# A change to a kernel

A Trainium2 kernel in raw Bass. Each change is traced through the code before it is run; then its result is given, and at the end why.

## The inputs

From the reference program:

~~~python
kernel_name = 'mk_decoder_preln_d1_seqx_r4_77c778'
~~~

The reference program's inputs, by name, type and shape:

~~~text
x: float32 [2, 1024, 256]
ctx_1024: float32 [2, 154, 256]
L0_attn_Wq: float32 [256, 256]
L0_attn_bq: float32 [256]
L0_attn_Wk: float32 [256, 256]
L0_attn_bk: float32 [256]
L0_attn_Wv: float32 [256, 256]
L0_attn_bv: float32 [256]
L0_xattn_g1: float32 [256]
L0_xattn_b1: float32 [256]
L0_xattn_g2: float32 [256]
L0_xattn_b2: float32 [256]
L0_xattn_Wq: float32 [256, 512]
L0_xattn_Wkv: float32 [256, 1024]
L0_xattn_Wout: float32 [512, 256]
L0_xattn_bout: float32 [256]
L0_ffn_Wr: float32 [256, 8]
L0_ffn_br: float32 [8]
L0_ffn_W1: float32 [8, 256, 256]
L0_ffn_b1: float32 [8, 256]
L0_ffn_W2: float32 [8, 256, 256]
L0_ffn_b2: float32 [8, 256]
~~~

## The kernel

This version passes the check below. Parts that the changes do not touch are left out, as marked.

~~~python
from contextlib import ExitStack
import concourse.bass as bass
from concourse import mybir
ALU = mybir.AluOpType
ACT = mybir.ActivationFunctionType
AX = mybir.AxisListType.X
F32 = mybir.dt.float32
F32R = mybir.dt.float32r
BF16 = mybir.dt.bfloat16
I32 = mybir.dt.int32
P = 128
B, S, D = 2, 1024, 256
M = 154
CT = 77
H, DH = 8, 64
E = 8
KB = D // P
TB = S // P
T = B * TB
N = B * S
# ... lines 21 to 24 left out
NBLK = H + H // HG
HM = H * M
REC = D + 4
# ... lines 28 to 32 left out
def at(off, n):
    return slice(off, off + n) if isinstance(off, int) else bass.ds(off, n)
def batch_of(t):
    return t // TB if isinstance(t, int) else (t >> 3).with_bounds(min_val=0, max_val=B - 1)
def known_zero(t):
    return isinstance(t, int) and t == 0
def build(nc, x, ctx_in, Wq, bq, Wk, bk, Wv, bv, g1, b1, g2, b2, WqX, Wkv, Wout, bout, Wr, br, W1, fb1, W2, fb2, out):
    X = x.rearrange("b (t p) d -> p (b t) d", p=P)
    OUT = out.rearrange("b s d -> (b s) d")
    slots = nc.dram_tensor("slots", [N, REC], F32)
# ... lines 43 to 45 left out
    with ExitStack() as whole:
        def sem(ctx, name):
            return ctx.enter_context(nc.semaphore(name))
        slab = whole.enter_context(nc.sbuf_tensor("slab", [P, SLAB], mybir.dt.uint8))
        origin = nc.sbuf_base - SLAB
        def lay(start, things):
            made = []
            for name, shape, dt in things:
                n = sizes[dt]
                for k in shape[1:]:
                    n *= k
                start = (start + 31) // 32 * 32
                made.append(nc.alloc_sbuf_tensor_at(name, shape, dt, offset=origin + start))
                start += n
            assert start <= SLAB, (start, SLAB)
            return made, start
        ps = whole.enter_context(nc.psum_tensor("ps", [P, 8, 512], F32))
        (ident, tri, ones, mhalf, tokens, cb, u, Ah, Al), end = lay(0, [
            ("ident", [P, P], F32), ("tri", [P, P], BF16), ("ones", [P, P], BF16), ("mhalf", [P, 4], F32),
            ("tokens", [P, T], I32),
            ("cb", [P, KB], F32),
            ("u", [P, T], F32),
            ("Ah", [P, KB, D], F32R), ("Al", [P, KB, D], F32R)])
        KW_AT = end = (end + 31) // 32 * 32
        (KWh, KWl), end = lay(end, [(f"KW{s}", [P, B * KB * HM], F32R) for s in "hl"])
        VW_AT = end
        (VWh, VWl), end = lay(end, [(f"VW{s}", [P, B * NBLK * D], F32R) for s in "hl"])
        XR_AT = end
        (xr,), end = lay(end, [("xr", [P, T * D], F32)])
        XT_AT = end
        (xhTh, xhTl), end = lay(end, [(f"xhT{s}", [P, B * KB * S], F32R) for s in "hl"])
        V_AT = end
        (Vh, Vl), TEMP = lay(end, [(f"V{s}", [P, T * D], F32R) for s in "hl"])
# ... lines 79 to 84 stand in the diff
        assert end <= VW_AT
        (wqx, wqTh, wqTl, wo, bqb, bkb, wqbk, prod), end = lay(VW_AT, [
            ("wqx", [P, KB, H * DH], F32), ("wqTh", [P, 4, D], F32R), ("wqTl", [P, 4, D], F32R), ("wo", [P, 4, D], F32),
            ("bqb", [P, D], F32), ("bkb", [P, D], F32), ("wqbk", [P, KB], F32), ("prod", [P, 5, D], F32)])
        assert end <= XR_AT
        (wv,), end = lay(V_AT + 14 * ROW, [("wv", [P, KB, D], F32)])
        assert end <= V_AT + T * ROW
        (wqr, wkr, aqh, akh, aql, akl), end = lay(V_AT + (T + 4) * ROW, [
            ("wqr", [P, KB, D], F32), ("wkr", [P, KB, D], F32), ("aqTh", [P, KB, D], F32R), ("akTh", [P, KB, D], F32R),
            ("aqTl", [P, KB, D], F32R), ("akTl", [P, KB, D], F32R)])
        assert end <= TEMP
        (kTh, kTl, vTh, vTl, vremh, vreml, woh, wol, wvh, wvl, xh, bvb, init, g2c, cst, cmv, crs, xst, xmv, xnm, xrs, qk), _ = lay(TEMP, [
# ... lines 97 to 103 left out
        with ExitStack() as ph:
# ... lines 105 to 108 left out
            Q = {n: sem(ph, "a_" + n) for n in names}
            x_in = [sem(ph, f"x_in{c}") for c in range(4)]
# ... lines 111 to 126 left out
            def pieces(q):
# ... lines 128 to 140 left out
                if kind == "kw":
                    _, k, h = q
# ... lines 143 to 155 left out
            def _(sp):
                wkv_in = Wkv.rearrange("(k p) e -> p k e", p=P)
                sp.dma_start(ctx_n[:], ctx_in.rearrange("b (a p) d -> p (b a) d", p=CT)).then_inc(Q["ctx_ld"], 16)
                sp.dma_start(xr3[:, 0:4, :], X[:, 0:4, :]).then_inc(x_in[0], 16)
                sp.dma_start(wqr[:], Wq.rearrange("(k p) e -> p k e", p=P)).then_inc(Q["wq_ld"], 16)
                sp.dma_start(wkr[:], Wk.rearrange("(k p) e -> p k e", p=P)).then_inc(Q["wk_ld"], 16)
                sp.dma_start(bqb[:], row(bq).broadcast_to([P, D])).then_inc(Q["bias_ld"], 16)
                sp.dma_start(bkb[:], row(bk).broadcast_to([P, D])).then_inc(Q["bias_ld"], 16)
                sp.dma_start(wv[:], Wv.rearrange("(k p) e -> p k e", p=P)).then_inc(Q["wv_ld"], 16)
                sp.dma_start(g2c[:, 0:KB], g2.rearrange("(k p) -> p k", p=P), allow_slow_non_contiguous=True).then_inc(Q["g2_ld"], 16)
                sp.dma_start(g2c[:, KB:2 * KB], b2.rearrange("(k p) -> p k", p=P), allow_slow_non_contiguous=True).then_inc(Q["g2_ld"], 16)
                sp.dma_start(wkv[:, :, keys], wkv_in[:, :, keys]).then_inc(Q["wk2_ld"], 16)
                sp.dma_start(wqx[:], WqX.rearrange("(k p) e -> p k e", p=P)).then_inc(Q["wqx_ld"], 16)
                sp.dma_start(wkv[:, :, values], wkv_in[:, :, values]).then_inc(Q["wv2_ld"], 16)
                sp.dma_start(xr3[:, 4:8, :], X[:, 4:8, :]).then_inc(x_in[1], 16)
                sp.dma_start(wo[:], Wout.rearrange("(j p) d -> p j d", p=P)).then_inc(Q["wo_ld"], 16)
                for c in range(2, 4):
                    sp.dma_start(xr3[:, 4 * c:4 * c + 4, :], X[:, 4 * c:4 * c + 4, :]).then_inc(x_in[c], 16)
                sp.dma_start(bvb[:], row(bv).broadcast_to([P, D])).then_inc(Q["bv_ld"], 16)
                sp.wait_ge(Q["init_done"], 2)
                for k in range(N // P):
                    sp.dma_start(slots[k * P:(k + 1) * P, :], init[:]).then_inc(slots_set, 16)
                sp.wait_ge(slots_set, 16 * (N // P))
            @block.gpsimd
            def _(pool):
# ... lines 181 to 212 left out
                def add_bv(c):
# ... lines 214 to 217 left out
                    g.tensor_tensor(xc, xc, bvb[:].rearrange("p (a d) -> p a d", a=1).broadcast_to([P, 4, D]), ALU.add).then_inc(Q["bv_done"], 1)
                for t in range(T):
# ... lines 220 to 229 left out
                    if t == 5:
# ... lines 231 to 233 left out
                        g.iota(init[:, REC - 1:REC].bitcast(I32), pattern=[[0, 1]], base=int(FAR), channel_multiplier=0).then_inc(Q["init_done"], 1)
                        g.iota(tokens[:], pattern=[[P, T]], base=0, channel_multiplier=1).then_inc(Q["iota_done"], 1)
# ... lines 236 to 239 left out
                    g.tensor_scalar(xh[:, t % 2, :], xr3[:, t, :], xnm[:, t:t + 1], xrs[:, t:t + 1], ALU.add, ALU.mult).then_inc(Q["xh_done"], 1)
# ... lines 241 to 244 left out
            def _(act):
                a = nc.scalar.activation
                def split_high(n):
                    ld, hi, raw = splits[n][:3]
                    act.wait_ge(Q[ld], 16)
                    a(hi, raw, ACT.Copy).then_inc(Q["split_hi"], 1)
                for q in items:
# ... lines 252 to 256 left out
                    if q == ("kv", 0):
                        split_high(2)
                        act.wait_ge(Q["dots_done"], 5)
                        for k in range(KB):
                            a(wvh[:, k, D:D + 2], wqbk[:, k:k + 1].broadcast_to([P, 2]), ACT.Copy).then_inc(Q["wcol_hi"], 1)
                    if q == ("T", 3):
                        split_high(3)
                    if kind == "T":
# ... lines 265 to 267 left out
                        a(dst, ps[:, t % 2, 0:D].rearrange("p (k n) -> p k n", k=KB), ACT.Copy).then_inc(Q["xt_hi"], 1)
                    elif kind == "V":
                        act.wait_ge(Q["v_mm"], t + 1)
                        a(Vh[:, t * D:(t + 1) * D], ps[:, 2 + t % 2, 0:D], ACT.Copy).then_inc(Q["v_hi"], 1)
                    else:
                        act.wait_ge(Q["unit_mm"], number[q] + 1)
                        if kind == "cn":
                            act.wait_ge(Q["g2_ld"], 32)
                            a(cnf[:, t, :], ps[:, 4 + number[q] % 4, 0:B * M], ACT.Identity, bias=g2c[:, KB + t:KB + t + 1],
                              scale=g2c[:, t:t + 1]).then_inc(Q["cn_aff"], 1)
                            act.wait_ge(Q["cn_aff"], t + 1)
                        src, hi, lo = pieces(q)
                        a(hi, src, ACT.Copy).then_inc(Q["unit_hi"], 1)
            @block.vector
            def _(dve):
                v = nc.vector
                def x_stats(tiles):
                    for t in tiles:
# ... lines 286 to 289 left out
                        if t % 4 == 3:
# ... lines 291 to 295 left out
                            v.tensor_scalar(xnm[:, 4 * c:t + 1], xmv[:, 4 * c:t + 1, 0], -1.0, None, ALU.mult).then_inc(Q["xvar"], 1)
# ... lines 297 to 312 left out
                for a in range(4):
                    v.tensor_scalar(ctx_n[:, a, :], ctx_n[:, a, :], cmv[:, a, 0:1], crs[:, a:a + 1],
                                    ALU.subtract, ALU.mult).then_inc(Q["cz"], 1)
                dve.wait_ge(Q["bias_ld"], 32)
                for n, (w, bias, to) in enumerate(((wqr[:, 0, :], bkb, wqbk[:, 0:1]), (wqr[:, 1, :], bkb, wqbk[:, 1:2]),
                                                   (wkr[:, 0, :], bqb, cb[:, 0:1]), (wkr[:, 1, :], bqb, cb[:, 1:2]),
                                                   (bqb[:], bkb, qk[:]))):
                    v.tensor_tensor_reduce(prod[:, n, :], w, bias[:], 1.0, 0.0, ALU.mult, ALU.add, to).then_inc(Q["dots_done"], 1)
# ... lines 321 to 349 left out
            def _(pe):
                def product(o, a, b, first=True, last=True):
                    nc.tensor.matmul(o, a[0], b[0], start=first, stop=False)
                    nc.tensor.matmul(o, a[0], b[1], start=False, stop=False)
                    return nc.tensor.matmul(o, a[1], b[0], start=False, stop=last)
                def unit(q):
# ... lines 356 to 392 left out
                    elif kind == "kw":
                        _, k, h = q
# ... lines 395 to 397 left out
                    elif kind == "vw":
                        _, b, j = q
# ... lines 400 to 436 left out
        PSC = D ** -0.5
        P2SC = DH ** -0.5
        with ExitStack() as ph:
            (GTh, GTl, Pr, PTh, PTl, P2, P2r, P2Th, P2Tl, x1s, x2s, rec, zn, xnTh, xnTl, z3, z3T, g1b, b1b, boutb, wr, brb, desc, base, sm, racc, oh, idx), _ = lay(TEMP, [
# ... lines 441 to 460 left out
                ("wr", [P, KB, E], F32),
                ("brb", [P, E], F32),
                ("desc", [P, E], F32),
                ("base", [P, E], F32),
                ("sm", [P, 160], F32),
                ("racc", [P, E], BF16),
                ("oh", [P, E], BF16),
                ("idx", [P, 1], I32)])
# ... lines 469 to 475 stand in the diff
            names = ("par_ld const_c g_mm g_hi g_lo s_mm s_max s_sh s_nb p_done rs_done tp_mm tp_hi tp_lo pv_mm "
                     "x1_done st1_done mv1_done v1_done r1_done z_done zg_done zn_done xb_done zt_mm xn_hi xn_lo "
                     "sim_mm max2 nb2_done exp2 rs2_done p2_done t2_mm t2_hi t2_lo out_mm x2_done st3_done mv3_done "
                     "v3_done r3_done z3_done zt3_mm zt3_sb lg_mm lg_done mx3_done nmx3_done e8_done w8_done wm_done "
                     "oh_done gate_done rg_done cnt_mm far_done pb_done q1_done q2_done slot_done idx_done racc_done "
                     "x2_out scattered idx_read token_set rec_x").split()
            Q = {n: sem(ph, n) for n in names}
            holes = [KW_AT, KW_AT + 4 * B * KB * HM, VW_AT, VW_AT + 4 * B * NBLK * D,
                     XT_AT, XT_AT + 4 * B * KB * S, V_AT, V_AT + 4 * T * D]
            W = {}
            for half in range(2):
                for n in range(2):
                    for part in range(3):
                        hole = holes[4 * half + 2 * n + min(part, 1)]
                        name, dt = f"W{n + 1}{('hi', 'lo', 'raw')[part]}{half}", (F32R, F32R, F32)[part]
                        (W[n, part, half],), _ = lay(hole, [(name, [P, E // 2, KB * D], dt)])
# ... lines 492 to 498 stand in the diff
                shares[s_] = (range(done, done + n_pool), range(done + n_pool, done + n_pool + n_dve))
                done += n_pool + n_dve
            assert done == len(order)
# ... lines 502 to 507 stand in the diff
                return (P2Thz, P2Tlz) if isinstance(t, int) and t == T - 1 else (P2Th, P2Tl)
            def piece(i, part):
                e, n = order[i]
                return W[n, part, e // (E // 2)][:, e % (E // 2), :]
            block = ph.enter_context(nc.Block())
            BIG = ps[:].rearrange("p b n -> p (b n)")
            def bank(i):
# ... lines 515 to 522 stand in the diff
                    slot(s, s % 2)
                with eng.Fori(*LOOP, 2) as s:
                    slot(s, 1)
                    slot(s + 1, 0)
                slot(LOOP[1], 1)
            def pairs(t):
                return t // 2 + 1 if isinstance(t, int) else (t >> 1) + 1
            def live(t):
                return not isinstance(t, int) or 0 <= t < T
            @block.sync
            def _(sp):
                sp.dma_start(g1b[:], row(g1).broadcast_to([P, D])).then_inc(Q["par_ld"], 16)
                sp.dma_start(b1b[:], row(b1).broadcast_to([P, D])).then_inc(Q["par_ld"], 16)
                sp.dma_start(boutb[:], row(bout).broadcast_to([P, D])).then_inc(Q["par_ld"], 16)
                sp.dma_start(wr[:], Wr.rearrange("(k p) e -> p k e", p=P)).then_inc(Q["par_ld"], 16)
# ... lines 538 to 552 stand in the diff
                def mm(o, a, b, first=False, last=False):
                    return nc.tensor.matmul(o, a, b, start=first, stop=last)
                def product(o, a, b, first=True, last=True):
                    mm(o, a[0], b[0], first)
                    mm(o, a[0], b[1])
                    return mm(o, a[1], b[0], False, last)
                def project(t):
                    if not isinstance(t, int) or t >= 2:
                        pe.wait_ge(Q["tp_lo"], 2 * (t - 1))
                    t_even = t if isinstance(t, int) else t.with_bounds(min_val=LOOP[0] + 1, max_val=T - 2)
                    for k in range(KB):
                        for d in range(KB):
                            o = at(batch_of(t) * ((KB - 1) * S) + d * S + t_even * P, 2 * P)
                            last = product(bank(4)[:, k * 2 * P:(k + 1) * 2 * P], (Ah[:, d, k * P:(k + 1) * P], Al[:, d, k * P:(k + 1) * P]),
                                           (xhTh[:, o], xhTl[:, o]), d == 0, d == KB - 1)
                    last.then_inc(Q["g_mm"], 1)
                def p_turn(t):
                    pe.wait_ge(Q["p_done"], t + 1)
                    if isinstance(t, int) and t + 1 >= T:
# ... lines 572 to 574 left out
                    if not isinstance(t, int) or t >= 3:
                        pe.wait_ge(Q["x2_done"], t - 2)
                    for n in range(TB):
                        last = nc.tensor.transpose(BIG[:, (3 * 4 + n) * P:(3 * 4 + n + 1) * P], Pr[:, n * P:(n + 1) * P], ident[:])
# ... lines 579 to 588 stand in the diff
                            h = (n - H) * HG
                            src = p2_of(t)[1][:, h:h + HG, :].rearrange("p h m -> p (h m)")
                            rows = RK
                        last = nc.tensor.transpose(BIG[0:rows, n * P:(n + 1) * P], src, ident[:])
                        if n % 4 == 3 or n == NBLK - 1:
                            last.then_inc(Q["t2_mm"], 1)
                def sim(t):
                    pe.wait_ge(Q["xn_lo"], t + 1)
                    b = batch_of(t)
                    for g in range(3):
                        if g == 2 and (not isinstance(t, int) or t >= 3):
# ... lines 600 to 608 left out
                def z3_turn(t):
# ... lines 610 to 612 left out
                    pe.wait_ge(Q["tp_lo"], 2 * T if isinstance(t, int) and t + 4 > T else 2 * (t + 4))
# ... lines 614 to 628 left out
                def logits(t):
                    if known_zero(t):
                        pe.wait_ge(Q["par_ld"], 80)
                    pe.wait_ge(Q["zt3_sb"], t + 1)
                    for k in range(KB):
                        last = mm(bank(4)[:, 0:E], z3T[:, k * P:(k + 1) * P], wr[:, k, :], k == 0, k == KB - 1)
                    last.then_inc(Q["lg_mm"], 1)
                def scores(t, odd):
                    pe.wait_ge(Q["g_lo"], pairs(t))
                    if not isinstance(t, int) or t >= 3:
                        pe.wait_ge(Q["t2_lo"], 3 * (t - 2) if not isinstance(t, int) or t - 2 <= T else 3 * T)
                    b = batch_of(t)
                    c = slice(odd * P, (odd + 1) * P)
# ... lines 642 to 648 stand in the diff
                    pe.wait_ge(Q["exp2"], 3 * T if isinstance(sim_tile, int) and sim_tile >= T else 3 * sim_tile + 3)
                    mm(bank(7)[:, 0:E], tri[:], oh[:], True, False)
                    mm(bank(7)[:, 0:E], ones[:], racc[:], False, True).then_inc(Q["cnt_mm"], 1)
                def outp(t, blocks):
# ... lines 653 to 655 left out
                    for n in blocks:
                        if n == 0:
                            pe.wait_ge(Q["tp_lo"], 2 * T if isinstance(t, int) and t + 3 > T else 2 * (t + 3))
                        if n % 4 == 0:
                            pe.wait_ge(Q["t2_lo"], 3 * t + n // 4 + 1)
                        rows = P if n < H else RK
# ... lines 662 to 667 left out
                def z_turn(t):
                    pe.wait_ge(Q["zn_done"], t + 1)
                    if not known_zero(t):
                        pe.wait_ge(Q["exp2"], 3 * (t - 1) + 1)
                    for k in range(KB):
                        d = slice(k * P, (k + 1) * P)
                        last = nc.tensor.transpose(bank(5)[:, d], zn[:, d], ident[:])
                    last.then_inc(Q["zt_mm"], 1)
                def slot(s, odd):
# ... lines 677 to 681 left out
                        sim(s - 2)
                    if live(s - 4):
                        z3_turn(s - 4)
                    if live(s - 1):
# ... lines 686 to 692 stand in the diff
                        count(s - 4, s - 2)
                    if live(s - 1):
                        z_turn(s - 1)
                    if odd and live(s + 1):
# ... lines 697 to 703 left out
                slots_of(pe, slot)
                p_turn(T - 1)
                p2_turn(T - 3)
                sim(T - 2)
# ... lines 708 to 715 stand in the diff
                z3_turn(T - 3)
                logits(T - 3)
                count(T - 3, T - 1)
                p2_turn(T - 1)
# ... lines 720 to 728 left out
            def _(act):
                a = nc.scalar.activation
                def p_hi(t):
                    for h in range(2):
                        act.wait_ge(Q["tp_mm"], 2 * t + h + 1)
                        a(PTh[:, h * 512:(h + 1) * 512], bank(3 + h), ACT.Copy).then_inc(Q["tp_hi"], 1)
                def p2_hi(t):
                    for g in range(3):
                        act.wait_ge(Q["t2_mm"], 3 * t + g + 1)
                        rows, n = (P, 512) if g < 2 else (RK, 256)
                        a(p2t_of(t)[0][0:rows, g * 512:g * 512 + n], bank(g)[0:rows, 0:n], ACT.Copy).then_inc(Q["t2_hi"], 1)
                def exp2(t):
                    for g in range(3):
                        act.wait_ge(Q["nb2_done"], 3 * t + g + 1)
                        for n in range(*SIMG[g]):
                            o = (n - SIMG[g][0]) * M
                            last = a(p2_of(t)[0][:, n * M:(n + 1) * M], bank(5 + g)[:, o:o + M], ACT.Exp, bias=nb2[:, n:n + 1], scale=P2SC,
# ... lines 746 to 756 stand in the diff
                        act.wait_ge(Q["gate_done"], t)
                    a(e8, lg, ACT.Exp, bias=nmx3, scale=1.0, accum_out=se).then_inc(Q["e8_done"], 1)
                def exps(t):
                    act.wait_ge(Q["s_nb"], t + 1)
# ... lines 761 to 767 stand in the diff
                def g_hi(t):
                    act.wait_ge(Q["g_mm"], pairs(t))
                    for k in range(KB):
                        last = a(GTh[:, k, :], bank(4)[:, k * 2 * P:(k + 1) * 2 * P], ACT.Identity, bias=cb[:, k:k + 1], scale=1.0)
                    last.then_inc(Q["g_hi"], 1)
                def weights_hi(s):
                    for share in shares[s]:
                        for i in share:
                            e, n = order[i]
                            act.wait_ge(w_ld[n, e // (E // 2)], 16)
                            a(piece(i, 0), piece(i, 2), ACT.Copy).then_inc(w_hi, 1)
                def slot(s, odd):
# ... lines 780 to 789 left out
                    if live(s - 1):
                        xn_hi(s - 1)
                    if odd and live(s + 1):
# ... lines 793 to 805 stand in the diff
                record(T - 3)
                gate(T - 3)
                weights_hi(T + 1)
                p2_hi(T - 1)
                record(T - 2)
                weights_hi(T + 2)
# ... lines 812 to 815 left out
            def _(pool):
                g = nc.gpsimd
                g.memset(racc[:], 0.0).then_inc(Q["const_c"], 1)
                g.iota(q8, pattern=[[1, E]], base=0, channel_multiplier=0, allow_small_or_imprecise_dtypes=True).then_inc(Q["const_c"], 1)
                pool.wait_ge(Q["const_c"], 2)
                g.tensor_scalar(desc[:], q8, -1.0, float(E), ALU.mult, ALU.add).then_inc(Q["const_c"], 1)
                g.tensor_scalar(base[:], q8, float(CAP), 0.0, ALU.mult, ALU.add).then_inc(Q["const_c"], 1)
                last_row = pool.to_reg(N - 1)
                pool.wait_ge(Q["par_ld"], 80)
                def affine(t):
# ... lines 826 to 828 left out
                    g.tensor_tensor(zn[:], zn[:], g1b[:], ALU.mult).then_inc(Q["zg_done"], 1)
                    pool.wait_ge(Q["zg_done"], t + 1)
                    g.tensor_tensor(zn[:], zn[:], b1b[:], ALU.add).then_inc(Q["zn_done"], 1)
                def residual(t):
                    g.tensor_tensor(xr[:, at(t * D, D)], x1s[:], boutb[:], ALU.add).then_inc(Q["xb_done"], 1)
                def norm(t):
                    pool.wait_ge(Q["rs2_done"], t + 1)
# ... lines 836 to 849 stand in the diff
                    g.tensor_tensor(r3_of(t), v3, mhalf[:, 0:1], ALU.pow).then_inc(Q["r3_done"], 1)
                def weights_lo(s):
                    for i in shares[s][0]:
                        pool.wait_ge(w_hi, i + 1)
                        g.tensor_tensor(piece(i, 1), piece(i, 2), piece(i, 0).bitcast(F32), ALU.subtract).then_inc(w_pool, 1)
                def slot(s, odd):
# ... lines 856 to 883 left out
            def _(dve):
                v = nc.vector
                def p_lo(t):
# ... lines 887 to 890 left out
                    v.reciprocal(rs, ssum).then_inc(Q["rs_done"], 1)
                def x2_p2lo(t, p):
                    def p2_lo(g):
                        if live(p):
                            dve.wait_ge(Q["t2_hi"], 3 * p + g + 1)
                            rows, n = (P, 512) if g < 2 else (RK, 256)
                            c = slice(g * 512, g * 512 + n)
                            p2h, p2l = p2t_of(p)
                            v.tensor_tensor(p2l[0:rows, c], bank(g)[0:rows, 0:n], p2h[0:rows, c].bitcast(F32), ALU.subtract).then_inc(Q["t2_lo"], 1)
                    if live(t):
                        dve.wait_ge(Q["out_mm"], t + 1)
                        dve.wait_ge(Q["xb_done"], t + 1)
                        if not known_zero(t):
                            dve.wait_ge(Q["rec_x"], t)
                            dve.wait_ge(Q["z3_done"], t)
                        v.tensor_tensor(x2s[:, 0:D], out_bank(t)[:, 0:D], xr[:, at(t * D, D)], ALU.add).then_inc(Q["x2_done"], 1)
                        dve.wait_ge(Q["x2_done"], t + 1)
                        dve.nop(nofuse=True)
                        v.bn_stats(st3, x2s[:, 0:D]).then_inc(Q["st3_done"], 1)
                    p2_lo(0)
                    if live(t):
                        dve.wait_ge(Q["st3_done"], t + 1)
                        dve.nop(nofuse=True)
                        v.bn_aggr(x2s[:, D:D + 2], st3).then_inc(Q["mv3_done"], 1)
                    p2_lo(1)
                    if live(t):
                        dve.wait_ge(Q["mv3_done"], t + 1)
                        v.tensor_scalar(v3, x2s[:, D + 1:D + 2], EPS, None, ALU.add).then_inc(Q["v3_done"], 1)
                    p2_lo(2)
                def max2(t):
                    for g in range(3):
# ... lines 922 to 926 left out
                        v.tensor_scalar(nb2[:, h0:h1], mx2[:, h0:h1], -P2SC, None, ALU.mult).then_inc(Q["nb2_done"], 1)
# ... lines 928 to 930 left out
                def x1_route1(t, r):
                    if live(t):
                        dve.wait_ge(Q["pv_mm"], t + 1)
                        dve.wait_ge(Q["rs_done"], t + 1)
                        if not known_zero(t):
                            dve.wait_ge(Q["xb_done"], t)
                        v.scalar_tensor_tensor(out=x1s[:], in0=bank(0)[:, 0:D], scalar=rs, in1=xr[:, at(t * D, D)], op0=ALU.mult,
                                               op1=ALU.add).then_inc(Q["x1_done"], 1)
                    if live(r):
                        if known_zero(r):
                            dve.wait_ge(Q["par_ld"], 80)
                        dve.wait_ge(Q["lg_mm"], r + 1)
                        v.tensor_tensor(lg, bank(4)[:, 0:E], brb[:], ALU.add).then_inc(Q["lg_done"], 1)
                    if live(t):
                        dve.wait_ge(Q["x1_done"], t + 1)
                        dve.nop(nofuse=True)
                        v.bn_stats(st1, x1s[:]).then_inc(Q["st1_done"], 1)
                    if live(r):
                        dve.wait_ge(Q["lg_done"], r + 1)
                        v.tensor_reduce(mx3, lg, AX, ALU.max).then_inc(Q["mx3_done"], 1)
                    if live(t):
                        dve.wait_ge(Q["st1_done"], t + 1)
                        dve.nop(nofuse=True)
                        v.bn_aggr(mv1, st1).then_inc(Q["mv1_done"], 1)
                    if live(r):
                        dve.wait_ge(Q["mx3_done"], r + 1)
                        v.tensor_scalar(nmx3, mx3, -1.0, None, ALU.mult).then_inc(Q["nmx3_done"], 1)
                    if live(t):
                        dve.wait_ge(Q["mv1_done"], t + 1)
                        v.tensor_scalar(v1, mv1[:, 1:2], 1.0 + EPS, EPS * EPS, ALU.mult, ALU.add).then_inc(Q["v1_done"], 1)
                def zee(t):
                    dve.wait_ge(Q["r1_done"], t + 1)
                    if not known_zero(t):
                        dve.wait_ge(Q["zt_mm"], t)
                    v.tensor_scalar(zn[:], x1s[:], mv1[:, 0:1], r1, ALU.subtract, ALU.mult).then_inc(Q["z_done"], 1)
                def recip2(t):
                    dve.wait_ge(Q["exp2"], 3 * t + 3)
                    v.reciprocal(rs2, ss2).then_inc(Q["rs2_done"], 1)
                def route2(t):
# ... lines 970 to 987 stand in the diff
                    dve.wait_ge(Q["s_sh"], t + 1)
                    v.tensor_scalar(nb, sh, ut, -PSC, ALU.subtract, ALU.mult).then_inc(Q["s_nb"], 1)
                def place(t):
                    dve.wait_ge(Q["cnt_mm"], t + 1)
                    cnt = bank(7)[:, 0:E]
                    v.tensor_scalar(far, cnt, float(CAP), FAR, ALU.is_ge, ALU.mult).then_inc(Q["far_done"], 1)
# ... lines 994 to 999 left out
                    v.tensor_tensor(far, far, oh[:], ALU.mult).then_inc(Q["q2_done"], 1)
                    dve.wait_ge(Q["q2_done"], t + 1)
                    v.tensor_reduce(slot_at, far, AX, ALU.add).then_inc(Q["slot_done"], 1)
                    dve.wait_ge(Q["slot_done"], t + 1)
                    dve.wait_ge(Q["rg_done"], t + 1)
                    dve.wait_ge(Q["racc_done"], t + 1)
                    if not known_zero(t):
                        dve.wait_ge(Q["idx_read"], t)
                    v.tensor_copy(idx[:], slot_at).then_inc(Q["idx_done"], 1)
                def xn_lo(t):
                    dve.wait_ge(Q["xn_hi"], t + 1)
                    v.tensor_tensor(xnTl[:], bank(5)[:, 0:D], xnTh[:].bitcast(F32), ALU.subtract).then_inc(Q["xn_lo"], 1)
                def g_lo(t):
                    dve.wait_ge(Q["g_hi"], pairs(t))
                    for k in range(KB):
                        last = v.scalar_tensor_tensor(out=GTl[:, k, :], in0=bank(4)[:, k * 2 * P:(k + 1) * 2 * P], scalar=cb[:, k:k + 1],
                                                      in1=GTh[:, k, :].bitcast(F32), op0=ALU.add, op1=ALU.subtract)
                    last.then_inc(Q["g_lo"], 1)
                def zee3(t):
                    dve.wait_ge(Q["r3_done"], t + 1)
                    v.tensor_scalar(z3[:], x2s[:, 0:D], x2s[:, D:D + 1], r3_of(t), ALU.subtract, ALU.mult).then_inc(Q["z3_done"], 1)
# ... lines 1021 to 1024 left out
                def slot(s, odd):
# ... lines 1026 to 1046 left out
                    if odd and live(s + 1):
                        g_lo(s + 1)
                dve.wait_ge(Q["const_c"], 4)
                g_lo(0)
                slots_of(dve, slot)
                x2_p2lo(T - 4, T - 3)
                zee3(T - 4)
# ... lines 1054 to 1065 stand in the diff
                max2(T - 1)
                z3t_copy(T - 3)
                x1_route1(T, T - 3)
                recip2(T - 1)
                x2_p2lo(T, T - 2)
# ... lines 1071 to 1077 stand in the diff
                z3t_copy(T - 2)
                zee3(T - 1)
                x1_route1(T, T - 2)
                route2(T - 2)
                place(T - 2)
                z3t_copy(T - 1)
                x1_route1(T, T - 1)
# ... lines 1085 to 1103 stand in the diff
            R = {n: sem(ph, "e_" + n) for n in names}
            block = ph.enter_context(nc.Block())
            def steps(slot):
                for s in range(E + 1):
                    slot(s)
            def here(e):
                return 0 <= e < E
            def w_of(n, e):
# ... lines 1112 to 1121 stand in the diff
                    nc.tensor.matmul(o, a[0], b[0], start=first, stop=False)
                    nc.tensor.matmul(o, a[0], b[1], start=False, stop=False)
                    return nc.tensor.matmul(o, a[1], b[0], start=False, stop=last)
                pe.wait_ge(b1_ld, 16)
                nc.tensor.transpose(ps[:, 6, 0:E * KB], b1rows[:], ident[0:E * KB, 0:E * KB]).then_inc(R["b1_mm"], 1)
# ... lines 1127 to 1171 left out
            def _(act):
                a = nc.scalar.activation
                for e in range(1, E, 2):
                    act.dma_start(rec[e][:], slots[e * CAP:(e + 1) * CAP, :].rearrange("(i p) c -> p i c", p=P)).then_inc(rec_ld[e], 16)
                def gated(e):
# ... lines 1177 to 1179 left out
                    for i in range(2):
                        a(xg[e % 2][:, i, :], rec[e][:, i, 0:D], ACT.Identity, bias=nm[:, e, i:i + 1],
                          scale=rec[e][:, i, D + 1:D + 2]).then_inc(R["xg_done"], 1)
                def turned(e):
                    act.wait_ge(R["xt_mm"], e + 1)
                    a(dTh[e % 2][:], ps[:, e % 2, :].rearrange("p (k c) -> p k c", k=KB), ACT.Copy).then_inc(R["dt_hi"], 1)
                def slot(s):
                    j = s % 2
                    if here(s):
                        act.wait_ge(R["h_mm"], s + 1)
                        for f in range(KB):
                            last = a(hf[j][:, f, :], ps[:, 2 + j, f * CAP:(f + 1) * CAP], ACT.Relu,
                                     bias=b1c[:, s * KB + f:s * KB + f + 1], scale=1.0)
                        last.then_inc(R["hf_done"], 1)
                        act.wait_ge(R["hf_done"], s + 1)
                        a(hTh[j][:], hf[j][:], ACT.Copy).then_inc(R["ht_hi"], 1)
# ... lines 1196 to 1202 left out
                a(b1c[:], ps[:, 6, 0:E * KB], ACT.Copy).then_inc(R["b1_done"], 1)
# ... lines 1204 to 1209 left out
            def _(dve):
                v = nc.vector
                def shift(e):
                    dve.wait_ge(rec_ld[e], 16)
                    v.scalar_tensor_tensor(out=nm[:, e, :], in0=rec[e][:, :, D], scalar=-1.0, in1=rec[e][:, :, D + 1],
                                           op0=ALU.mult, op1=ALU.mult).then_inc(R["nm_done"], 1)
# ... lines 1216 to 1220 left out
                def slot(s):
# ... lines 1222 to 1227 left out
                    if here(s - 1):
                        e, j = s - 1, (s - 1) % 2
                        if e == 0:
                            dve.wait_ge(b2_ld, 16)
                        if e >= 2:
                            dve.wait_ge(token_out[j], 32 * (e // 2))
                        for i in range(2):
                            r = rec[e][:, i, :]
                            dve.wait_ge(R["o_mm"], 2 * e + i + 1)
                            v.tensor_tensor(res[j][:, i, :], ps[:, 4 + 2 * i + j, 0:D], b2r[:, e * D:(e + 1) * D], ALU.add).then_inc(R["t_done"], 1)
                            dve.wait_ge(R["t_done"], 2 * e + i + 1)
                            v.scalar_tensor_tensor(out=res[j][:, i, :], in0=res[j][:, i, :], scalar=r[:, D + 2:D + 3], in1=r[:, 0:D],
                                                   op0=ALU.mult, op1=ALU.add).then_inc(R["res_done"], 1)
# ... lines 1241 to 1246 left out
            def _(pool):
                g = nc.gpsimd
                last_row = pool.to_reg(N - 1)
# ... lines 1250 to 1256 left out
                for j in range(2):
                    pool.wait_ge(token_out[j], 16 * E)
# ... lines 1259 to 1275 left out
~~~

## The check

Each version is built for the chip and then run in the instruction-level simulator with its race detector on. The run must end, and the outputs must be finite and agree with the reference within bounds. A version can fail by a data race, a semaphore race, a deadlock, NaN or inf, wrong values, a read of memory that it has not written, or a refusal by the build. The simulator fills memory that was never written with NaN and refuses most reads of bytes that still belong to an earlier tile.

## Change 1, to the kernel above

~~~diff
--- before.py
+++ after.py
@@ -79,6 +79,8 @@
         xr3 = xr[:].rearrange("p (t c) -> p t c", c=D)
         ROW = 4 * D
         slots_set = sem(whole, "slots_set")
+        b1_ld = sem(whole, "b1_ld")
+        b2_ld = sem(whole, "b2_ld")
         (ctx_n, cnf, cnTh, cnTl, wkv, wkvh, wkvl), end = lay(KW_AT, [
             ("ctx_n", [CT, 4, D], F32), ("cnf", [P, KB, B * M], F32), ("cnTh", [P, KB, B * M], F32R), ("cnTl", [P, KB, B * M], F32R),
             ("wkv", [P, KB, 2 * H * DH], F32), ("wkvh", [P, KB, 2 * H * DH], F32R), ("wkvl", [P, KB, 2 * H * DH], F32R)])
@@ -469,7 +471,7 @@
             st1, mv1, r1, v1 = sm[:, 0:6], sm[:, 6:8], sm[:, 8:9], sm[:, 9:10]
             mx, sh, nb, ssum, rs = (sm[:, c:c + 1] for c in range(10, 15))
             mx2, nb2, ss2, rs2 = sm[:, 16:24], sm[:, 24:32], sm[:, 32:40], sm[:, 40:48]
-            st3, r3s, v3 = sm[:, 48:54], (sm[:, 54:55], sm[:, 112:113]), sm[:, 55:56]
+            st3, r3s, v3 = sm[:, 48:54], [sm[:, c:c + 1] for c in (54, 112, 113, 114)], sm[:, 55:56]
             lg, e8, w8 = sm[:, 56:64], sm[:, 64:72], sm[:, 72:80]
             mx3, nmx3, se, wm, slot_at = (sm[:, c:c + 1] for c in range(80, 85))
             far, pb, q8 = sm[:, 88:96], sm[:, 96:104], sm[:, 104:112]
@@ -492,7 +494,7 @@
             w_ld = {(n, half): sem(ph, f"w{n + 1}_ld{half}") for half in range(2) for n in range(2)}
             w_hi = sem(ph, "w_hi")
             w_pool = sem(ph, "w_pool")
-            SPLIT = {T - 1: (6, 0), T: (3, 1), T + 1: (2, 1), T + 2: (2, 1)}
+            SPLIT = {T - 1: (6, 0), T: (3, 0), T + 1: (2, 2), T + 2: (1, 2)}
             order = [(e, n) for e in range(E) for n in range(2)]
             shares, done = {}, 0
             for s_, (n_pool, n_dve) in SPLIT.items():
@@ -502,6 +504,11 @@
             (P2z, P2rz), _ = lay(XT_AT + 4 * KB * S, [("P2_last", [P, HM], F32), ("P2r_last", [P, H, REM], F32)])
             (P2Thz,), _ = lay(XT_AT + 4 * (B + 1) * KB * S, [("P2Th_last", [P, NBLK * P], F32R)])
             (P2Tlz,), _ = lay(V_AT + TB * ROW, [("P2Tl_last", [P, NBLK * P], F32R)])
+            (rec_last,), _ = lay(holes[1] + 4 * (E // 2) * KB * D, [("rec_last", [P, REC], F32)])
+            (b1rows,), _ = lay(holes[0] + 4 * (E // 2) * KB * D, [("b1rows", [E * KB, P], F32)])
+            (b2r,), _ = lay(XR_AT, [("b2r", [P, E * D], F32)])
+            def rec_of(t):
+                return rec_last if isinstance(t, int) and t == T - 1 else rec
             def p2_of(t):
                 return (P2z, P2rz) if isinstance(t, int) and t == T - 1 else (P2, P2r)
             def p2t_of(t):
@@ -515,8 +522,10 @@
                 return ps[:, i, :]
             def out_bank(t):
                 return bank(6 if isinstance(t, int) and t == T - 1 else 3)
+            def score_bank(t):
+                return 6 if isinstance(t, int) and t == 1 else 1
             def r3_of(t):
-                return r3s[isinstance(t, int) and t == T - 1]
+                return r3s[t - (T - 4) if isinstance(t, int) and t > T - 4 else 0]
             LOOP = (5, T - 1)
             def slots_of(eng, slot):
                 for s in range(LOOP[0]):
@@ -538,15 +547,18 @@
                 sp.dma_start(brb[:], row(br).broadcast_to([P, E])).then_inc(Q["par_ld"], 16)
                 def rows_out(t):
                     sp.wait_ge(Q["rec_x"], t + 1)
-                    sp.dma_start(OUT[at(t * P, P), :], rec[:, 0:D]).then_inc(Q["x2_out"], 16)
+                    sp.dma_start(OUT[at(t * P, P), :], rec_of(t)[:, 0:D]).then_inc(Q["x2_out"], 16)
                 with sp.Fori(0, TB) as t:
                     rows_out(t)
                 for half in range(2):
                     for n, w in enumerate((W1, W2)):
                         sp.dma_start(W[n, 2, half][:].rearrange("p e (k f) -> p e k f", k=KB),
                                      w[half * (E // 2):(half + 1) * (E // 2)].rearrange("e (k p) f -> p e k f", p=P)).then_inc(w_ld[n, half], 16)
-                with sp.Fori(TB, T) as t:
+                sp.dma_start(b1rows[:], fb1.rearrange("e (k p) -> (e k) p", p=P)).then_inc(b1_ld, 16)
+                sp.dma_start(b2r[:], fb2.rearrange("(a e) d -> a (e d)", a=1).broadcast_to([P, E * D])).then_inc(b2_ld, 16)
+                with sp.Fori(TB, T - 1) as t:
                     rows_out(t)
+                rows_out(T - 1)
                 sp.wait_ge(Q["x2_out"], 16 * T)
             @block.tensor
             def _(pe):
@@ -579,10 +591,11 @@
                         if n % 4 == 3:
                             last.then_inc(Q["tp_mm"], 1)
                 def p2_turn(t):
-                    pe.wait_ge(Q["p2_done"], t + 1)
                     pe.wait_ge(Q["x1_done"], T if isinstance(t, int) and t + 2 > T else t + 2)
                     pe.wait_ge(Q["p_done"], T if isinstance(t, int) and t + 3 > T else t + 3)
                     for n in range(NBLK):
+                        if n % 4 == 0:
+                            pe.wait_ge(Q["p2_done"], 3 * t + n // 4 + 1)
                         if n < H:
                             src, rows = p2_of(t)[0][:, n * M:n * M + P], P
                         else:
@@ -642,7 +655,7 @@
                     for h in range(2):
                         for k in range(KB):
                             o = at((b * KB + k) * S + h * 512, 512)
-                            last = product(bank(1 + h), (GTh[:, k, c], GTl[:, k, c]), (xhTh[:, o], xhTl[:, o]), k == 0, k == KB - 1)
+                            last = product(bank(score_bank(t) + h), (GTh[:, k, c], GTl[:, k, c]), (xhTh[:, o], xhTl[:, o]), k == 0, k == KB - 1)
                     last.then_inc(Q["s_mm"], 1)
                 def count(t, sim_tile):
                     pe.wait_ge(Q["oh_done"], t + 1)
@@ -686,7 +699,10 @@
                         pv(s - 1)
                     if live(s - 4):
                         logits(s - 4)
-                    scores(s, odd)
+                    if not (isinstance(s, int) and s == 1):
+                        scores(s, odd)
+                    if known_zero(s):
+                        scores(1, 1)
                     if live(s - 3):
                         outp(s - 3, range(OUT_SPLIT))
                     if live(s - 4):
@@ -708,8 +724,8 @@
                 z3_turn(T - 4)
                 pv(T - 1)
                 outp(T - 3, range(NBLK))
+                z_turn(T - 1)
                 logits(T - 4)
-                z_turn(T - 1)
                 count(T - 4, T - 2)
                 sim(T - 1)
                 p2_turn(T - 2)
@@ -746,11 +762,11 @@
                                      accum_out=ss2[:, n:n + 1])
                         last.then_inc(Q["exp2"], 1)
                 def record(t):
-                    if not known_zero(t):
+                    if not known_zero(t) and rec_of(t) is rec:
                         act.wait_ge(Q["scattered"], 16 * t)
                         act.wait_ge(Q["x2_out"], 16 * t)
                     act.wait_ge(Q["mv3_done"], t + 1)
-                    a(rec[:, 0:D + 1], x2s[:, 0:D + 1], ACT.Copy).then_inc(Q["rec_x"], 1)
+                    a(rec_of(t)[:, 0:D + 1], x2s[:, 0:D + 1], ACT.Copy).then_inc(Q["rec_x"], 1)
                 def gate(t):
                     act.wait_ge(Q["nmx3_done"], t + 1)
                     if not known_zero(t):
@@ -761,7 +777,8 @@
                     if not known_zero(t):
                         act.wait_ge(Q["tp_mm"], 2 * t)
                         act.wait_ge(Q["rs_done"], t)
-                    a(Pr[:], BIG[:, 512:1536], ACT.Exp, bias=nb, scale=PSC, accum_out=ssum).then_inc(Q["p_done"], 1)
+                    o = score_bank(t) * 512
+                    a(Pr[:], BIG[:, o:o + S], ACT.Exp, bias=nb, scale=PSC, accum_out=ssum).then_inc(Q["p_done"], 1)
                 def xn_hi(t):
                     act.wait_ge(Q["zt_mm"], t + 1)
                     a(xnTh[:], bank(5)[:, 0:D], ACT.Copy).then_inc(Q["xn_hi"], 1)
@@ -793,13 +810,13 @@
                         g_hi(s + 1)
                 g_hi(0)
                 slots_of(act, slot)
-                weights_hi(T - 1)
                 p_hi(T - 1)
                 p2_hi(T - 3)
+                weights_hi(T - 1)
                 exp2(T - 2)
                 record(T - 4)
+                xn_hi(T - 1)
                 gate(T - 4)
-                xn_hi(T - 1)
                 weights_hi(T)
                 exp2(T - 1)
                 p2_hi(T - 2)
@@ -836,14 +853,15 @@
                     p2, p2r = p2_of(t)
                     p3 = p2[:].rearrange("p (h m) -> p h m", h=H)
                     r3d = rs2.rearrange("p (h a) -> p h a", a=1)
-                    g.tensor_tensor(p3[:, :, 0:P], p3[:, :, 0:P], r3d.broadcast_to([P, H, P]), ALU.mult)
+                    for h in (slice(0, H // 2), slice(H // 2, H)):
+                        g.tensor_tensor(p3[:, h, 0:P], p3[:, h, 0:P], r3d[:, h, :].broadcast_to([P, H // 2, P]), ALU.mult).then_inc(Q["p2_done"], 1)
                     g.tensor_tensor(p2r[:], p3[:, :, P:M], r3d.broadcast_to([P, H, REM]), ALU.mult).then_inc(Q["p2_done"], 1)
                 def scatter(t):
                     pool.wait_ge(Q["idx_done"], t + 1)
                     pool.wait_ge(Q["token_set"], t + 1)
                     pool.nop(nofuse=True)
                     g.indirect_dma_start(out=slots[:, :], out_offset=bass.IndirectOffsetOnAxis(ap=idx[:], axis=0),
-                                         in_=rec[:], in_offset=None, bounds_check=last_row,
+                                         in_=rec_of(t)[:], in_offset=None, bounds_check=last_row,
                                          oob_is_err=False, engine_sem=Q["idx_read"]).then_inc(Q["scattered"], 16)
                 def rstd3(t):
                     pool.wait_ge(Q["v3_done"], t + 1)
@@ -970,18 +988,19 @@
                     dve.wait_ge(Q["e8_done"], t + 1)
                     v.scalar_tensor_tensor(out=w8, in0=e8, scalar=1.0, in1=desc[:], op0=ALU.is_ge, op1=ALU.mult).then_inc(Q["w8_done"], 1)
                     dve.wait_ge(Q["rec_x"], t + 1)
-                    v.tensor_copy(rec[:, REC - 1:REC].bitcast(I32), tokens[:, at(t, 1)]).then_inc(Q["token_set"], 1)
-                    gt = rec[:, D + 2:D + 3]
+                    v.tensor_copy(rec_of(t)[:, REC - 1:REC].bitcast(I32), tokens[:, at(t, 1)]).then_inc(Q["token_set"], 1)
+                    gt = rec_of(t)[:, D + 2:D + 3]
                     v.reciprocal(gt, se).then_inc(Q["gate_done"], 1)
                     dve.wait_ge(Q["w8_done"], t + 1)
                     v.tensor_reduce(wm, w8, AX, ALU.max).then_inc(Q["wm_done"], 1)
                     dve.wait_ge(Q["wm_done"], t + 1)
                     v.tensor_scalar(oh[:], w8, wm, None, ALU.is_equal).then_inc(Q["oh_done"], 1)
                     dve.wait_ge(Q["gate_done"], t + 1)
-                    v.tensor_tensor(rec[:, D + 1:D + 2], r3_of(t), gt, ALU.mult).then_inc(Q["rg_done"], 1)
+                    v.tensor_tensor(rec_of(t)[:, D + 1:D + 2], r3_of(t), gt, ALU.mult).then_inc(Q["rg_done"], 1)
                 def smax(t):
                     dve.wait_ge(Q["s_mm"], t + 1)
-                    v.tensor_reduce(mx, BIG[:, 512:1536], AX, ALU.max).then_inc(Q["s_max"], 1)
+                    o = score_bank(t) * 512
+                    v.tensor_reduce(mx, BIG[:, o:o + S], AX, ALU.max).then_inc(Q["s_max"], 1)
                     dve.wait_ge(Q["s_max"], t + 1)
                     ut = u[:, at(t, 1)]
                     v.tensor_tensor(sh, mx, ut, ALU.add).then_inc(Q["s_sh"], 1)
@@ -1054,12 +1073,13 @@
                 p_lo(T - 1)
                 max2(T - 2)
                 z3t_copy(T - 4)
-                x1_route1(T - 1, T - 4)
+                x1_route1(T - 1, T)
                 recip2(T - 2)
                 zee(T - 1)
-                route2(T - 4)
                 x2_p2lo(T - 3, T)
                 xn_lo(T - 1)
+                x1_route1(T, T - 4)
+                route2(T - 4)
                 zee3(T - 3)
                 place(T - 4)
                 weights_lo(T)
@@ -1071,7 +1091,8 @@
                 route2(T - 3)
                 place(T - 3)
                 weights_lo(T + 1)
-                x2_p2lo(T - 2, T - 1)
+                x2_p2lo(T, T - 1)
+                x2_p2lo(T - 2, T)
                 zee3(T - 2)
                 weights_lo(T + 2)
                 x2_p2lo(T - 1, T)
@@ -1085,19 +1106,17 @@
                 route2(T - 1)
                 place(T - 1)
         with ExitStack() as ph:
-            things = [("nm", [P, E, 2], F32), ("b2r", [P, E * D], F32), ("b1c", [P, E * KB], F32), ("b1rows", [E * KB, P], F32)]
+            things = [("nm", [P, E, 2], F32), ("b1c", [P, E * KB], F32)]
             for j in range(2):
                 things += [(f"xg{j}", [P, 2, D], F32), (f"dTh{j}", [P, KB, CAP], F32R), (f"dTl{j}", [P, KB, CAP], F32R),
                            (f"hf{j}", [P, KB, CAP], F32), (f"hTh{j}", [P, KB, CAP], F32R), (f"hTl{j}", [P, KB, CAP], F32R),
                            (f"res{j}", [P, 2, D], F32)]
-            (nm, b2r, b1c, b1rows, *by_parity), _ = lay(TEMP, things)
+            (nm, b1c, *by_parity), _ = lay(TEMP, things)
             xg, dTh, dTl, hf, hTh, hTl, res = zip(by_parity[:7], by_parity[7:])
             rec = []
             for half in range(2):
                 made, _ = lay(VW_AT + 4 * D * NBLK * (2 * half + 1), [(f"rec{e}", [P, 2, REC], F32) for e in range(4 * half, 4 * half + 4)])
                 rec += made
-            b1_ld = sem(ph, "b1_ld")
-            b2_ld = sem(ph, "b2_ld")
             rec_ld = [sem(ph, f"rec_ld{e}") for e in range(E)]
             token_out = [sem(ph, f"token_out{j}") for j in range(2)]
             names = "b1_mm b1_done nm_done xg_done xt_mm dt_hi dt_lo h_mm hf_done ht_hi ht_lo o_mm t_done res_done".split()
@@ -1112,10 +1131,8 @@
                 return [W[n, part, e // (E // 2)][:, e % (E // 2), :] for part in range(2)]
             @block.sync
             def _(sp):
-                sp.dma_start(b1rows[:], fb1.rearrange("e (k p) -> (e k) p", p=P)).then_inc(b1_ld, 16)
                 for e in range(0, E, 2):
                     sp.dma_start(rec[e][:], slots[e * CAP:(e + 1) * CAP, :].rearrange("(i p) c -> p i c", p=P)).then_inc(rec_ld[e], 16)
-                sp.dma_start(b2r[:], fb2.rearrange("(a e) d -> a (e d)", a=1).broadcast_to([P, E * D])).then_inc(b2_ld, 16)
             @block.tensor
             def _(pe):
                 def product(o, a, b, first, last):
~~~

### Trace

1. The hunks, in order.
- b1_ld and b2_ld move to the outer context.
- r3s grows to sm columns 54, 112, 113, 114.
- SPLIT changes to (6,0), (3,0), (2,2), (1,2).
- rec_last, b1rows and b2r are laid over KWl, KWh and xr; rec_of is new.
- score_bank puts tile 1's scores in banks 6 and 7; r3_of takes one of four columns.
- The sync queue loads b1rows and b2r in phase 2, and the last row tile is peeled.
- p2_turn waits on p2_done in thirds.
- scores(1,1) runs in slot 0; the PE tail moves z_turn(T-1) before logits(T-4).
- record skips two waits for the last tile; exps and smax take a variable bank pair.
- The ACT tail moves weights_hi(T-1) and xn_hi(T-1).
- norm splits its product; scatter and route2 use rec_of.
- The DVE tail is reordered; phase 3 drops two buffers and two loads.

2. Sizes. T=16 and HM=1232. Each KW tensor is 4·2·2·1232 = 19712 bytes, 9856 per batch if batch is outermost. A W piece tensor takes 4·2·256·4 = 8192 bytes at each hole. rec_last sits in KWl at 8192..9232 and b1rows in KWh at 8192..8704. Both lie beyond W and inside the first 9856 bytes. A (k, b) order would already have W overwrite live batch-1 columns, so batch is outermost.

3. Is KWh batch 0 dead when b1rows lands? The sync queue first finishes `with sp.Fori(0, TB)`, whose last trip waits for rec_x >= 8. record(7) waits mv3_done 8, which follows out_mm 8, which follows sim(7). The last batch-0 reader has completed.

4. b2r covers 8·256·4 = 8192 bytes at XR_AT, exactly xr tiles 0..7. The last reader of tile 7 is `v.tensor_tensor(x2s[:, 0:D], out_bank(t)[:, 0:D], xr[...])`. rec_x 8 follows x2_done 8 through bn_stats and mv3, so residual(7) and x2(7) are both over. In phase 3 the PE waits b1_ld and the DVE waits b2_ld at e == 0; rec and the TEMP buffers lie elsewhere. Each semaphore has one 16-count DMA. Closed.

5. sm has 160 columns; the named ones end at q8 = 104:112 and old column 112. Columns 113 and 114 are free. r3_of gives 0 up to t=12, then 1, 2, 3 for 13, 14, 15. route2(12) now follows x2(13), and rstd3(13) writes a different column. That is covered.

6. SPLIT sums to 6+3+4+3 = 16. Pool gets 0-5, 6-8, 9-10, 13; DVE gets 11-12 and 14-15. ACT walks pool share then DVE share, so `w_hi` reaches i+1 in order. The DVE share at T is empty.

7. scores(1,1) in slot 0. It waits g_lo pairs(1)=1, already needed by scores(0), and takes GT columns 128..255. Who else uses banks 6 and 7 early? sim(0) writes 5..7 in slot 2, and count starts at slot 4. The PE tail for s=T reads p_turn(s-1), p2_turn(s-3), sim(s-2). On that order p_turn(1) precedes sim(0), though slot's lines 677-681 are left out. p_turn(1) waits p_done 2, so exps(1), and before it smax(1), have read the banks. exps and smax use offset 6·512 = 3072 to 4096, within BIG. g_hi(2) needs g_mm 2, from a project issued after both scores. The Trainium skill's TensorE page states that matmuls complete in program order, so GT is free by then.

8. scores(2) returns to banks 1 and 2, after p_turn(1)'s p_done 2, hence after exps(0). No bank conflict there.

9. p2_done now rises three per tile: heads 0-3, heads 4-7, remainder. The waits at n=0,4,8 are 3t+1, 3t+2, 3t+3, matching the sources (n<4, n<8, p2r). While the pool builds p2r it only reads P2. The halves `r3d[:, h, :]` have shape [P,4,1], legally broadcast to [P,4,128] in SBUF. No other printed line waits on p2_done.

10. rs2 reuse: recip2(15) overwrites what norm(14) reads. x1_route1(T,13) precedes it and waits lg_mm 14; logits(13) follows p2_turn(14) on PE, whose third wait is 45, norm(14)'s last increment. The split keeps this order.

11. Tail as a graph. ACT: p_hi(15), p2_hi(13), weights_hi(15), exp2(14), record(12), xn_hi(15), gate(12). p2_hi(13) needs p2_turn(13), with norm(13), x1(14) and exps(15) from slot 15, none behind weights_hi. DVE: x1_route1(15,T) needs pv(15); recip2(14) needs exp2(14); zee(15) feeds affine(15), then z_turn(15), then xn_hi(15). PE z_turn(15) follows outp(13), which needs only t2_lo of 13, the first DVE tail item. Its exp2 wait is 43, met by exp2(14).

12. Could the pool block before affine(15)? Its tail is left out. Before the change, place(12) already came after xn_lo(15), and count(12) after z_turn(15), so scatter(12) or the racc update could not precede affine(15). Before the change, x2(13) also already came after zee(15) on DVE, and zee(15) needs affine(15), so rstd3(13) could not precede affine(15) either. No cycle.

13. gate(12) waits nmx3_done 13 from x1_route1(T,12), after xn_lo(15), after xn_hi(15), which ACT now issues first. logits(12) needs zt3_sb 13 from z3t_copy(12), earlier on DVE. z3_turn(13) waits z3_done 14, and zee3(13) is behind route1(12), so bank 4 has been read.

14. `x2_p2lo(T, T-1)` precedes x2(14). p2_lo(15) needs p2_hi(15), thus p2_turn(15), after count(13), plus norm(15). The old interleaving required p2_lo(1) of tile 15 before v3_done 15, so norm(15) already stood before rstd3(14). weights_lo(T+1) needs w_hi 13; ACT reaches it after gate(13), which needs no later DVE item. P2Thz and P2Tlz are separate, so outp(14) keeps its operands. x2(14) still waits rec_x 14 and z3_done 14.

15. Does rec_last get every column? record writes 0..256, route2 writes 259, 258 and 257, scatter(15) waits idx_done and token_set, and place waits rg_done. The two waits record(15) drops protected only rec. SP's peeled rows_out(15) waits rec_x 16 and reads rec_last; the total stays 16·T. KWl batch 0 was finished long before.

16. The riskiest new access is tile 1's scores in banks 6 and 7, closed by p_turn's `pe.wait_ge(Q["p_done"], t + 1)` ahead of sim(0). The remaining risk is a left-out pool or slot line. The forecast is a pass, with a deadlock in the reordered tail as the main alternative.

Verdict before the run: it passes the check (chance of passing: 82 in 100).

### Result

The version failed with a data race.

~~~text
RaceCondition: Single-core race (core 0)
WRITE(idx_1197) without proper synchronization with prior op READ(idx_1197) that updates scattered to 240, but this WRITE only waited on scattered >= 224.
Prior Instruction I-3623 :  PL DMACopy out=[dt.float32@slots_set:[[260, 2048], [1, 260]]] in=[dt.float32@rec_1181_set:[[260, 128], [1, 260]], dt.int32@idx_1197_set:[[1, 128], [1, 1]], R[Pool_val_2047_3438]] queue=qPoolDynamic mode=Copy oob_is_err=False cce_op=AluOpType.bypass single_packet=False ant_dge_precooked=False  update:S[scattered]+=16 update:S[idx_read]++1
Current Instruction I-4530 : DVE TensorCopy wait:S[idx_read]>=15 out=[dt.int32@idx_1197_set:[[1, 128], [1, 1]]] in=[dt.float32@sm_1194_set+84:[[160, 128], [1, 1]]]  update:S[idx_done]++1
~~~

## Trying a fix

The prior instruction is scatter(14). It reads idx, and its completion takes scattered to 15·16 = 240. The current one is place(15)'s `v.tensor_copy(idx[:], slot_at)`: its idx_read >= 15 is satisfied, but that increment is separate from the DMA's completion, which the detector requires. Before the change, record(15) waited for scattered >= 240, and route2(15) passed that order to DVE through rec_x >= 16. The new `rec_of(t) is rec` test drops that wait, leaving only record(14)'s 16·14 = 224. Step 15 missed this: rec_last replaces rec, but idx is still shared. A repair must order place(15) after scatter(14)'s completion. Waiting directly before the idx write needs no new storage and leaves record(15) free; earlier tiles still get this order through rec_x.

~~~diff
--- before.py
+++ after.py
@@ -1025,4 +1025,6 @@
                     if not known_zero(t):
                         dve.wait_ge(Q["idx_read"], t)
+                    if rec_of(t) is rec_last:
+                        dve.wait_ge(Q["scattered"], 16 * t)
                     v.tensor_copy(idx[:], slot_at).then_inc(Q["idx_done"], 1)
                 def xn_lo(t):
~~~

place(15) now waits for 240, so scatter(14) has completed before idx changes. scatter(14) needs place(14) and token_set 15, both earlier on DVE, and the existing idx_read wait already requires its issue, so no new cycle is expected. scatter(15)'s increment follows idx_done 16 and therefore this wait. x2_out also lost a wait, but its final count covers all 16 transfers. Left-out pool lines and a later phase-3 fault are the remaining risks. Chance of passing: 90 in 100.

The patched version passed the check.

The run confirms that the added wait for `scattered` closes the reported race and that none of the checked faults shows behind it; the patched version was not run on a chip. The patch cures the fault: `place(15)` is again ordered after `scatter(14)`, and `record(15)` stays free. Given up is any overlap of the last index write, and what waits for it, with `scatter(14)`. The try says that a repair "must order place(15) after scatter(14)'s completion", which is too strict: an index tensor of its own for tile 15 would also end the sharing of `idx`.

## Why change 1 failed

The deciding rule comes from the message: the race detector takes the DMA's read of `idx` to last until its `scattered` increment, and does not accept a wait on `idx_read` in its place. Whether a chip would be harmed is unclear and was not run; it turns on when `engine_sem` fires relative to the read of the offsets.

The trace in hindsight. Step 15 went wrong: "The two waits record(15) drops protected only rec." It assumed that a wait guards only the buffer that the waiting engine writes next.

Two printed places show otherwise. `scatter` names `idx[:]` as well as `rec_of(t)[:]`, and only its completion raises `scattered`. In the failing version, the printed lines of `place` hold no wait on `scattered`; their only wait on the earlier scatter is `dve.wait_ge(Q["idx_read"], t)`. Step 15 listed `place`'s wait on `rg_done`, but used it only to show that the record was filled.

Step 16 therefore ranked the wrong access as riskiest, and it placed the remaining risk in left-out lines although both racing accesses are printed. Step 11 also overstates in saying that outp(13) "needs only t2_lo of 13": at `n == 0` the printed `outp` also waits for `tp_lo` of 2·16 = 32, likely the count that `p_lo(15)`, a later DVE tail item, brings about. `p_lo(15)` still stands ahead of `zee(15)`, so this makes no cycle. The recounted figures in steps 2, 4, 6 and 10 hold against the printed lines. The trace named no second fault; the deadlock that it kept as an alternative does not appear, since the patched version, with the same order of tail calls, passed.

To carry over. When a wait is dropped because one buffer of a DMA is given its own copy, list every other operand of that DMA, its index tensor included, and follow the dropped wait through later semaphores to each later write of what the DMA reads, and each later read or write of what it writes, that no other wait orders.
